# A change to a kernel

A Trainium2 kernel in raw Bass. Each change is traced through the code before it is run; then its result is given, and at the end why.

## The inputs

The reference program's inputs, by name, type and shape:

~~~text
L0_attn_x: float32 [16, 512, 256]
L0_attn_Wq: float32 [256, 256]
L0_attn_bq: float32 [256]
L0_attn_Wk: float32 [256, 256]
L0_attn_bk: float32 [256]
L0_attn_Wv: float32 [256, 256]
L0_attn_bv: float32 [256]
L0_attn_Wo: float32 [256, 256]
L0_ffn_router_w: float32 [8, 256]
L0_ffn_router_b: float32 [8]
L0_ffn_temperature: float32 [1]
L0_ffn_wg: float32 [8, 256, 512]
L0_ffn_wp: float32 [8, 256, 512]
L0_ffn_wo: float32 [8, 512, 256]
~~~

## The kernel

This version passes the check below. Parts that the changes do not touch are left out, as marked.

~~~python
from contextlib import ExitStack
import concourse.bass as bass
from concourse import mybir
ALU = mybir.AluOpType
ACT = mybir.ActivationFunctionType
AX_X = mybir.AxisListType.X
F32 = mybir.dt.float32
U32 = mybir.dt.uint32
BF16 = mybir.dt.bfloat16
P = 128
NEG = -1.0e9
LN_EPS = 1e-5
Q_PART = (0, 0, 1, 0, 2, 1)
K_PART = (0, 1, 0, 2, 0, 1)
PAIRS = len(Q_PART)
MISC = [
    ("q_proj", 1, 0, "act", "cur", (0, 1, 3, 4)),
    ("xn_cols", 0, 1, "act", "routed", (5,)),
    ("xn_cols", 1, 0, "act", "routed", (7,)),
    ("max_rows", 3, 1, "act", "prev", (7,)),
    ("k_proj", 1, 0, "act", "cur", (9, 11, 12, 13)),
    ("router", 0, 1, "dve", "routed", (10,)),
    ("out_rows", 1, 1, "dve", "prev", (13,)),
    ("v_proj", 0, 0, "dve", "cur", (16, 17, 19, 20)),
    ("col_sums", 0, 1, "act", "routed", (21,)),
    ("max_rows", 0, 1, "act", "cur", (24,)),
    ("out_rows", 2, 1, "dve", "prev", (27,)),
    ("v_proj", 1, 0, "dve", "cur", (29, 31, 33, 34)),
    ("col_sums", 1, 1, "act", "routed", (32,)),
    ("x_cols", 0, 1, "act", "next", (35,)),
    ("x_cols", 1, 0, "act", "next", (38,)),
    ("max_rows", 1, 1, "act", "cur", (38,)),
    ("out_rows", 3, 1, "dve", "prev", (40,)),
    ("q_proj", 0, 0, "act", "next", (41, 43, 44, 45)),
    ("col_sums", 2, 1, "act", "routed", (43,)),
    ("att_cols", 0, 1, "act", "prev", (46,)),
    ("k_proj", 0, 0, "act", "next", (47, 48, 49, 51)),
    ("att_cols", 1, 1, "act", "prev", (49,)),
    ("att_out", 0, 1, "dve", "prev", (52, 53, 55, 56)),
    ("ranks", 0, 0, "dve", "routed", (54,)),
    ("att_out", 1, 0, "dve", "prev", (57, 59, 60, 61)),
    ("max_rows", 2, 1, "act", "cur", (58,)),
    ("out_rows", 0, 1, "dve", "cur", (60,)),
]
def same_batch(arg):
    return arg < 3
def present(b, who):
    return {"cur": b < 16, "prev": 0 < b < 17, "next": b < 15, "routed": b > 1}[who]
def bank_of(name, arg):
    return next(bank for n, a, bank, _, _, _ in MISC if (n, a) == (name, arg))
def jobs_before(b, name, arg):
    n = 0
    for other, a, bank, _, who, _ in MISC:
        if (other, a) == (name, arg):
            return n
        if bank == bank_of(name, arg) and present(b, who):
            n += 1
    raise ValueError(name)
def jobs_in(b, bank):
    return sum(1 for _, _, bk, _, who, _ in MISC if bk == bank and present(b, who))
def filled(b, name, arg):
    bank = bank_of(name, arg)
    if isinstance(b, int):
        return sum(jobs_in(i, bank) for i in range(b)) + jobs_before(b, name, arg) + 1
    ahead = jobs_in(0, bank) + jobs_in(1, bank) - 2 * jobs_in(2, bank)
    return b * jobs_in(2, bank) + (ahead + jobs_before(2, name, arg) + 1)
def build(nc, x, Wq, bq, Wk, bk, Wv, bv, Wo, router_w, router_b, temperature, wg, wp, wo, out, dbg=None):
    B, N, E = x.shape
    H, D = 16, E // 16
    NE, _, FF = wg.shape
    KT = E // P
    TT = N // P
    GROUPS, GH = 4, 4
    STEP = GH * TT
    UNITS = GROUPS * STEP
    QROWS = PAIRS * D
    MASK_ROW = QROWS
    MAX_ROW = QROWS + 2
    SROWS = MAX_ROW + 3
    K_LAST, K_FIRST, MINUS, Q_FIRST, Q_LAST = range(5)
    BATCH_TILES = B * TT
    SCALE = float(D) ** -0.5
    J = BATCH_TILES
    TOP = 2
    REGION = B * N + P
    MIN_TILES = TOP * B * N // P
    NT = (TOP * B * N + NE * (P - 1)) // P
    ROW = E + 2
    ITERS = 3
    IOTAS = 9
    ROUTE_START = 12
    PERIOD = 11
    FT = FF // P
    assert out.shape[0] == B * N + P
    assert (B, TT, KT, H) == (16, 4, 2, 16)
    with ExitStack() as ctx:
        def sb(name, shape, dt):
            return ctx.enter_context(nc.sbuf_tensor(name, shape, dt))
        def psum(name, shape, dt):
            return ctx.enter_context(nc.psum_tensor(name, shape, dt))
        def sem(name):
            return ctx.enter_context(nc.semaphore(name))
# ... lines 103 to 111 left out
        xin = sb("xin", [P, TT, E], F32)
# ... lines 113 to 126 left out
        mxparts = sb("mxparts", [P, 2, TT, 3, GH], BF16)
# ... lines 128 to 148 left out
        sc = sb("sc", [P, TT, NE], F32)
        ex = sb("ex", [P, TT, NE], F32)
        row_red = sb("row_red", [P, TT], F32)
        row_log = sb("row_log", [P, TT], F32)
        col_red = sb("col_red", [P, 2, NE], F32)
        col_log = sb("col_log", [P, NE], F32)
        gates = sb("gates", [P, TT, NE], F32)
        match = sb("match", [P, TT, NE], F32)
        sel = sb("sel", [P, TOP, TT, NE], F32)
        chosen = sb("chosen", [P, TT + 1, NE], F32)
        topv = sb("topv", [P, TOP, TT], F32)
        slotf = sb("slotf", [P, TT, NE], F32)
        posf = sb("posf", [P, TOP, TT], F32)
# ... lines 162 to 190 left out
        slots_d = nc.dram_tensor("slots_scratch", (NE * REGION + (NT - MIN_TILES + 1) * P, ROW), F32, kind="Internal").ap()
# ... lines 192 to 208 left out
        s1_full, s1_read = sem("s1_full"), sem("s1_read")
# ... lines 210 to 214 left out
        job_read = [sem("job_read0"), sem("job_read1")]
        split_step = sem("split_step")
        parts_set = [sem("parts_set0"), sem("parts_set1")]
        msplit_step = sem("msplit_step")
        mhigh_set = sem("mhigh_set")
# ... lines 220 to 222 left out
        base_set = sem("base_set")
        base_stored = sem("base_stored")
        tinv_set = sem("tinv_set")
        less_row_max, row_exp_set = sem("less_row_max"), sem("row_exp_set")
        row_sum_set, row_log_set = sem("row_sum_set"), sem("row_log_set")
        part_max_set, col_max_set = sem("part_max_set"), sem("col_max_set")
        less_col_max, col_exp_set = sem("less_col_max"), sem("col_exp_set")
        balanced, gates_set = sem("balanced"), sem("gates_set")
        route_const = sem("route_const")
        iota_set = sem("iota_set")
        route_chain = sem("route_chain")
        dve_chain = sem("dve_chain")
        sel_set = sem("sel_set")
# ... lines 236 to 255 left out
        def is_reg(v):
            return not isinstance(v, int)
        def wait(eng, s, v):
            if is_reg(v) or v > 0:
                eng.wait_ge(s, v)
        def wait_apart(eng, s, v):
            wait(eng, s, v)
            if is_reg(v):
                eng.sem_inc(passed, 1)
        def here(b, who):
            return True if is_reg(b) else present(b, who)
        def over_batches(eng, body):
            for b in range(3):
                body(b)
            with eng.Fori(3, B - 1) as b:
                body(b)
            for b in range(B - 1, B + 2):
                body(b)
        def emptied(b, at, engine):
            return [(n, a) for n, a, _, e, who, places in MISC
                    if places[-1] + 1 == at and e == engine and here(b, who)]
        def wait_other(eng, sems, b, name, arg, bank):
            if bank_of(name, arg) != bank:
                wait(eng, sems[bank_of(name, arg)], filled(b, name, arg))
        def wait_job(eng, b, name, arg):
            wait(eng, job_full[bank_of(name, arg)], filled(b, name, arg))
        @block.tensor
        def _(pe):
            def mm(o, l, r, start=True, stop=True):
                return nc.tensor.matmul(o, l, r, start=start, stop=stop)
# ... lines 286 to 371 left out
            def score_max(b, g, s):
                n = b * UNITS + g * STEP + s
                h, t = GH * g + s // TT, s % TT
                if s == 0:
                    pe.wait_ge(stack_placed[g], (b + 1) * 16 * 2 * PAIRS)
                    if not is_reg(b) and b == 0:
                        pe.wait_ge(edges_placed, 16 * 7)
                wait(pe, s1_read, n - 1)
                mm(s1[:, s % 2, :], qst[0:MAX_ROW, h, t * P:(t + 1) * P], kst[0:MAX_ROW, h, :]).then_inc(s1_full, 1)
            def score_keys(b, g, u):
                n = b * UNITS + g * STEP + u
                h, t = GH * g + u % GH, u // GH
                if u == 0:
                    pe.wait_ge(max_placed[g], (b + 1) * 16 * 3)
                wait(pe, exp_done, n - {0: 1, 1: 4, 2: 4}.get(u, 3) + 1)
                mm(s2[:, u % 3, :], kst[0:SROWS, h, t * P:(t + 1) * P], qst[0:SROWS, h, :]).then_inc(s2_full, 1)
            def weigh_values(b, g, t):
                pe.wait_ge(exp_done, b * UNITS + g * STEP + GH * (t + 1))
                if t == 0:
                    wait(pe, o_read, b * GROUPS + g)
                    name = ("v_proj", g // 2)
                    vb = b
                    wait(pe, job_read[bank_of(*name)], filled(vb, *name))
                for j in range(GH):
                    last = mm(pv[32 * j:32 * j + 32, :], vau[:, t, GH * g + j, :], prob[:, t % 2, j, :],
                              t == 0, t == TT - 1)
                last.then_inc(pv_part, 1)
            def body(b):
                for step in range(GROUPS):
                    g2 = (step + 2) % GROUPS
                    b2 = b if step >= 2 else b - 1
                    g3 = (step + 1) % GROUPS
                    b3 = b if step >= 3 else b - 1
                    do2 = here(b, "cur" if step >= 2 else "prev")
                    do3 = here(b, "cur" if step >= 3 else "prev")
                    for s in range(STEP):
                        if here(b, "cur"):
                            score_max(b, step, s)
                        if do2:
                            score_keys(b2, g2, s)
                        if s == 2 and do3:
                            weigh_values(b3, g3, TT - 1)
                        if s in (6, 10, 14) and do2:
                            weigh_values(b2, g2, (s - 6) // 4)
                        for name, arg, _, _, who, places in MISC:
                            if STEP * step + s in places and here(b, who):
                                job(b, name, arg, places.index(STEP * step + s), len(places))
# ... lines 419 to 433 left out
            def turn_in(i):
                pe.wait_ge(tin_loaded, 16 * (i + 1))
                wait(pe, tinT_read, i)
                for e in range(KT):
                    last = nc.tensor.transpose(tile_t[:, e * P:(e + 1) * P], tin[:, e * P:(e + 1) * P], ident[:, :])
                last.then_inc(tinT_full, 1)
            def up(i, w, o, expert, full, read):
                pe.wait_ge(tinT_read, i + 1)
                wait(pe, read, i)
                for e in range(KT):
                    last = nc.tensor.matmul(o, tinT[:, e, :], w[:, bass.ds(expert * KT + e, 1), :],
                                            start=e == 0, stop=e == KT - 1)
                last.then_inc(full, 1)
            def turn_hidden(i):
                pe.wait_ge(h_set, i + 1)
                wait(pe, hT_read, i)
                for f in range(FT):
                    last = nc.tensor.transpose(tile_hT[:, f * P:(f + 1) * P], hsb[:, f * P:(f + 1) * P], ident[:, :])
                last.then_inc(hT_full, 1)
            def down(i, expert):
                pe.wait_ge(hT_read, i + 1)
                wait(pe, y_read, i)
                for f in range(FT):
                    last = nc.tensor.matmul(tile_y, hT[:, f, :], wos[:, bass.ds(expert * FT + f, 1), :],
                                            start=f == 0, stop=f == FT - 1)
                last.then_inc(y_full, 1)
# ... lines 460 to 485 left out
        def _(act):
            def copy(o, i):
                return nc.scalar.activation(o, i, ACT.Copy)
# ... lines 489 to 507 left out
            for e in range(KT):
                act.wait_ge(w_turned, 10 + e)
                copy(xc[:, e, :], s1[:, e, :]).then_inc(w_copied, 1)
            def project_out(qk, m, src, dst):
                scale = SCALE if qk == 0 else 1.0
                return nc.scalar.activation(dst, src, ACT.Identity, bias=bias[:, m, qk:qk + 1], scale=scale)
            for qk in range(2):
                act.wait_ge(w_turned, 12 + qk)
                project_out(qk, 0, misc[:, qk, :], qk32[:, qk, 0, :])
                project_out(qk, 0, misc[:, qk, :], parts[:, 0, qk, 0, :]).then_inc(w_copied, 1)
            def job(b, name, arg):
                bank = bank_of(name, arg)
# ... lines 520 to 538 left out
                elif name == "att_cols":
                    if is_reg(b) or b > 1:
                        wait_other(act, job_full, b - 1, "att_out", 1, bank)
                    last = copy(attc[:, arg, :], src)
                elif name == "xn_cols":
                    if is_reg(b) or b > 2:
                        wait_other(act, job_full, b - 1, "router", 0, bank)
                    last = copy(xnc[:, arg, :], src)
                elif name == "col_sums":
                    last = nc.scalar.activation(col_log[:, :], src[:, 0:NE], ACT.Ln)
                last.then_inc(job_read[bank], 1)
            def exps(b, g, u):
                n = b * UNITS + g * STEP + u
                t = u // GH
                act.wait_ge(s2_full, n + 1)
                if u % GH == 0:
                    wait(act, pv_part, (b * GROUPS + g) * TT + t - 1)
                nc.scalar.activation(prob[:, t % 2, u % GH, :], s2[:, u % 3, :], ACT.Exp).then_inc(exp_done, 1)
            def outputs(b, g):
                n = b * GROUPS + g
                act.wait_ge(pv_part, (n + 1) * TT)
                pg = (g - 1) % GROUPS
                pb = b if g else b - 1
                it = pb + 1 if pg else pb
                if is_reg(n) or n > 0:
                    wait(act, job_full[bank_of("out_rows", pg)], filled(it, "out_rows", pg))
                copy(o32[:, :], pv[:, :]).then_inc(o_read, 1)
            def route(n, at):
                at -= ROUTE_START
                it = at // PERIOD
                if 0 <= it < ITERS:
                    if at % PERIOD == 1:
                        act.wait_ge(less_row_max, n * ITERS + it + 1)
                        nc.scalar.activation(ex[:, :, :], sc[:, :, :], ACT.Exp).then_inc(row_exp_set, 1)
                    if at % PERIOD == 3:
                        act.wait_ge(row_sum_set, n * ITERS + it + 1)
                        nc.scalar.activation(row_log[:, :], row_red[:, :], ACT.Ln).then_inc(row_log_set, 1)
                    if at % PERIOD == 7:
                        act.wait_ge(less_col_max, n * ITERS + it + 1)
                        nc.scalar.activation(ex[:, :, :], sc[:, :, :], ACT.Exp).then_inc(col_exp_set, 1)
                elif at == PERIOD * ITERS + 1:
                    act.wait_ge(balanced, n + 1)
                    nc.scalar.activation(gates[:, :, :], sc[:, :, :], ACT.Exp).then_inc(gates_set, 1)
            def body(b):
                for step in range(GROUPS):
                    g2 = (step + 2) % GROUPS
                    b2 = b if step >= 2 else b - 1
                    g3 = (step + 1) % GROUPS
                    b3 = b if step >= 3 else b - 1
                    for s in range(STEP):
                        if here(b, "cur" if step >= 2 else "prev"):
                            exps(b2, g2, s)
                        if s == 3 and here(b, "cur" if step >= 3 else "prev"):
                            outputs(b3, g3)
                        if here(b, "routed"):
                            route(b - 2, STEP * step + s)
                        for name, arg in emptied(b, STEP * step + s, "act"):
                            job(b, name, arg)
            over_batches(act, body)
            def tile(i, first=False, last=False):
                if not last:
                    act.wait_ge(g_full, i + 1)
                    wait(act, h_set, i)
                    nc.scalar.activation(gsb[:, :], s1[:, 0, :], ACT.Relu).then_inc(g_read, 1)
                if not first:
                    act.wait_ge(hT_full, i)
                    wait(act, y_full, i - 1)
                    copy(hT[:, :, :], s2[:, 0, :].rearrange("p (f n) -> p f n", f=FT)).then_inc(hT_read, 1)
            tile(0, first=True)
            tile(1)
# ... lines 609 to 612 left out
        def _(dve):
            nc.vector.memset(vau[:, :, :, D:2 * D], 1.0).then_inc(const_set, 1)
            nc.vector.memset(nhalf[:, :], -0.5).then_inc(const_set, 1)
            tt, ts, red = nc.vector.tensor_tensor, nc.vector.tensor_scalar, nc.vector.tensor_reduce
            def along(a):
                return a.unsqueeze(2).broadcast_to([P, TT, NE])
            def per_expert(a):
                return a.unsqueeze(1).broadcast_to([P, TT, NE])
            def ln_statistics(which, src, b, tiles):
                if 0 in tiles:
                    wait(dve, ln_done[which], b * TT)
                for t in tiles:
                    nc.vector.bn_stats(stats[:, which, t, :], src[:, t, :]).then_inc(ln_stats[which], 1)
            def ln_means(which, b):
                for t in range(TT):
                    wait_apart(dve, ln_stats[which], b * TT + t + 1)
                    nc.vector.bn_aggr(mv[:, which, t, :], stats[:, which, t, :]).then_inc(ln_mean[which], 1)
            def ln_apply(which, dst, src, b, tiles):
                dve.wait_ge(ln_rstd[which], b + 1)
                for t in tiles:
                    nc.vector.tensor_scalar(dst[:, t, :], src[:, t, :], mv[:, which, t, 0:1], rstd[:, which, t:t + 1],
                                            ALU.subtract, ALU.mult).then_inc(ln_done[which], 1)
            def job(b, name, arg):
                bank = bank_of(name, arg)
# ... lines 637 to 645 left out
                elif name == "out_rows":
# ... lines 647 to 649 left out
                    if is_reg(b) or b > 1 or (arg, b) not in ((0, 0),):
                        wait(dve, job_read[bank_of("out_rows", pa)], filled(it, "out_rows", pa))
                    nc.vector.reciprocal(rden[:, :, :], rows[:, :, :, D]).then_inc(rden_set, 1)
                    dve.wait_ge(rden_set, bb * GROUPS + arg + 1)
                    if arg == 0 and (is_reg(bb) or bb > 0):
# ... lines 655 to 668 left out
                elif name == "ranks":
                    tt(slotf[:, :, :], src[:, 0:TT * NE].rearrange("p (t n) -> p t n", t=TT),
                       per_expert(next_slot[:, :]), ALU.add).then_inc(slotf_set, 1)
                    dve.wait_ge(slotf_set, b - 1)
                    last = tt(next_slot[:, :], next_slot[:, :], src[:, TT * NE:(TT + 1) * NE], ALU.add)
                last.then_inc(job_read[bank], 1)
            routed = [0]
            ROUTE_LINKS = 29
            def route(n, at):
                def link(ins):
                    routed[0] += 1
                    ins.then_inc(route_chain, 1)
                    dve.wait_ge(route_chain, n * ROUTE_LINKS + routed[0])
                at -= ROUTE_START
                if at == 0:
                    routed[0] = 0
                    wait(dve, job_read[bank_of("router", 0)], filled(n + 2, "router", 0))
                    link(ts(sc[:, :, :], sc[:, :, :], tinv[:, 0:1], None, ALU.mult))
                it = at // PERIOD
                if at % PERIOD == 0 and 0 < it <= ITERS:
                    wait(dve, job_read[bank_of("col_sums", it - 1)], filled(n + 2, "col_sums", it - 1))
                    last = tt(sc[:, :, :], sc[:, :, :], per_expert(col_log[:, :]), ALU.subtract)
                    if it < ITERS:
                        link(last)
                    else:
                        last.then_inc(balanced, 1)
                if 0 <= it < ITERS:
                    done = n * ITERS + it + 1
                    if at % PERIOD == 0:
                        link(red(row_red[:, :], sc[:, :, :], AX_X, ALU.max))
                        tt(sc[:, :, :], sc[:, :, :], along(row_red[:, :]), ALU.subtract).then_inc(less_row_max, 1)
                    if at % PERIOD == 2:
                        dve.wait_ge(row_exp_set, done)
                        red(row_red[:, :], ex[:, :, :], AX_X, ALU.add).then_inc(row_sum_set, 1)
                    if at % PERIOD == 4:
                        dve.wait_ge(row_log_set, done)
# ... lines 705 to 707 left out
                    if at % PERIOD == 6:
                        dve.wait_ge(col_max_set, done)
                        tt(sc[:, :, :], sc[:, :, :], per_expert(col_red[:, 1, :]), ALU.subtract).then_inc(less_col_max, 1)
                if at == 18:
                    wait(dve, srow_placed[1], 16 * TT * n)
                    nc.vector.tensor_copy(srow[:, 1, :, 0:E], srow[:, 0, :, 0:E]).then_inc(srow_set, 1)
                if at == 35:
                    dve.wait_ge(gates_set, n + 1)
                    link(red(row_red[:, :], gates[:, :, :], AX_X, ALU.add))
                    link(ts(row_red[:, :], row_red[:, :], 1e-8, None, ALU.add))
                    link(nc.vector.reciprocal(row_red[:, :], row_red[:, :]))
                    link(tt(gates[:, :, :], gates[:, :, :], along(row_red[:, :]), ALU.mult))
                if at in (36, 38):
                    c = (at - 36) // 2
                    if c:
                        link(nc.vector.scalar_tensor_tensor(out=gates[:, :, :], in0=sel[:, 0, :, :], scalar=-4.0,
                                                            in1=gates[:, :, :], op0=ALU.mult, op1=ALU.add))
                    link(red(topv[:, c, :], gates[:, :, :], AX_X, ALU.max))
                    link(tt(match[:, :, :], gates[:, :, :], along(topv[:, c, :]), ALU.is_equal))
                if at in (37, 39):
                    c = (at - 37) // 2
                    link(tt(match[:, :, :], match[:, :, :], per_expert(rev[:, :]), ALU.mult))
                    link(red(row_red[:, :], match[:, :, :], AX_X, ALU.max))
                    link(tt(sel[:, c, :, :], along(row_red[:, :]), per_expert(rev[:, :]), ALU.is_equal))
                if at == 40:
                    tt(chosen[:, 0:TT, :], sel[:, 0, :, :], sel[:, 1, :, :], ALU.add).then_inc(sel_set, 1)
                if at == 41:
                    link(tt(row_red[:, :], topv[:, 0, :], topv[:, 1, :], ALU.add))
                    link(ts(row_red[:, :], row_red[:, :], 1e-8, None, ALU.add))
                    link(nc.vector.reciprocal(row_red[:, :], row_red[:, :]))
                    tt(srow[:, :, :, E + 1], topv[:, :, :], row_red[:, :].unsqueeze(1).broadcast_to([P, TOP, TT]),
                       ALU.mult).then_inc(srow_set, 1)
                    ts(srow[:, :, :, E], srow[:, :, :, E], float(N), None, ALU.add).then_inc(srow_set, 1)
                if at == 44:
                    dve.wait_ge(slotf_set, n + 1)
                    link(tt(sel[:, :, :, :], sel[:, :, :, :],
                            slotf[:, :, :].unsqueeze(1).broadcast_to([P, TOP, TT, NE]), ALU.mult))
                    link(red(posf[:, :, :], sel[:, :, :, :], AX_X, ALU.add))
                    nc.vector.tensor_copy(sidx[:, :, :], posf[:, :, :]).then_inc(srow_set, 1)
                    assert routed[0] == ROUTE_LINKS
            def maxima(b, g, s):
                n = b * UNITS + g * STEP + s
                if s == 0:
                    wait(dve, mparts_set, b * GROUPS + g - 1)
                dve.wait_ge(s1_full, n + 1)
                nc.vector.tensor_reduce(mx[:, g % 2, s % TT, s // TT:s // TT + 1], s1[:, s % 2, :], AX_X, ALU.max)\
                    .then_inc(s1_read, 1)
            def body(b):
                for step in range(GROUPS):
                    for s in range(STEP):
                        if here(b, "cur"):
                            maxima(b, step, s)
                        at = (step, s)
                        if here(b, "next"):
                            if at == (0, 5):
                                dve.wait_ge(x_loaded, 16 * (b + 2))
                            if at in ((0, 5), (0, 7)):
                                ln_statistics(0, xin, b + 1, ((0, 1) if s == 5 else (2, 3)))
                            if at == (0, 9):
                                ln_means(0, b + 1)
                            if at in ((1, 7), (1, 11)):
                                ln_apply(0, xin, xin, b + 1, ((0, 1) if s == 7 else (2, 3)))
                        if here(b, "prev"):
                            if at in ((3, 10), (3, 15)):
                                i = (s - 10) // 5
                                wait(dve, job_read[bank_of("att_out", i)], filled(b, "att_out", i))
                                ln_statistics(1, xres, b - 1, (2 * i, 2 * i + 1))
                        if here(b, "routed"):
                            if at == (0, 0):
                                ln_means(1, b - 2)
                            if at == (0, 2):
                                if is_reg(b) or b > 2:
                                    dve.wait_ge(srow_placed[0], 16 * TT * (b - 2))
                                    dve.wait_ge(base_set, b - 2)
                                    wait(dve, job_full[bank_of("xn_cols", 1)], filled(b - 1, "xn_cols", 1))
                                ln_apply(1, xn, xres, b - 2, range(TT))
                        if here(b, "routed"):
                            route(b - 2, STEP * step + s)
                        for name, arg in emptied(b, STEP * step + s, "dve"):
                            job(b, name, arg)
# ... lines 788 to 793 left out
            dve.wait_ge(tinv_set, 1)
            nc.vector.reciprocal(tinv[:, :], tinv[:, :]).then_inc(tinv_set, 1)
            dve.wait_ge(tinv_set, 2)
            dve.wait_ge(iota_set, IOTAS)
            over_batches(dve, body)
            count = [0]
            def link(ins):
                count[0] += 1
                ins.then_inc(dve_chain, 1)
                dve.wait_ge(dve_chain, count[0])
            wait(dve, job_read[bank_of("ranks", 0)], filled(B + 1, "ranks", 0))
            link(ts(padf[:, :], next_slot[:, :], pidx[:, 0:1], None, ALU.add))
            nc.vector.tensor_copy(padu[:, :], padf[:, :]).then_inc(pads_set, 1)
            n_e = count1[:, :]
            link(tt(n_e, next_slot[0:1, :], regoff[0:1, :], ALU.subtract))
# ... lines 809 to 825 left out
            def turn_out(i):
                dve.wait_ge(tinT_full, i + 1)
                nc.vector.tensor_copy(meta[:, 0, :], tin[:, E:E + 2]).then_inc(meta_taken, 1)
                nc.vector.tensor_copy(tinT[:, :, :], s2[:, 2, 0:KT * P].rearrange("p (k n) -> p k n", k=KT))\
                    .then_inc(tinT_read, 1)
# ... lines 831 to 862 left out
        def _(pool):
# ... lines 864 to 876 left out
            def rsqrt(which, b):
                wait_apart(pool, ln_mean[which], TT * (b + 1))
                nc.gpsimd.tensor_scalar(varp[:, which, :], mv[:, which, :, 1], LN_EPS, None, ALU.add)\
                    .then_inc(ln_varp[which], 1)
                wait_apart(pool, ln_varp[which], b + 1)
                nc.gpsimd.tensor_tensor(rstd[:, which, :], varp[:, which, :], nhalf[:, :], ALU.pow)\
                    .then_inc(ln_rstd[which], 1)
            def split_rest(value, hi, mid, lo, left, step_sem, done, n):
                nc.gpsimd.tensor_tensor(left, value, hi, ALU.subtract).then_inc(step_sem, 1)
                wait_apart(pool, step_sem, 2 * n + 1)
                nc.gpsimd.tensor_copy(mid, left).then_inc(step_sem, 1)
                wait_apart(pool, step_sem, 2 * n + 2)
                nc.gpsimd.tensor_tensor(lo, left, mid, ALU.subtract).then_inc(done, 1)
            def split_qk(b, m, qk):
                n = 4 * b + 2 * m + qk
                if is_reg(n) or n > 0:
                    if qk == 1:
                        wait_apart(pool, parts_set[m], 2 * b + 1)
                    elif m == 1:
                        wait_apart(pool, parts_set[0], 2 * b + 2)
                    else:
                        wait_apart(pool, parts_set[1], 2 * b)
                hi, mid, lo = (parts[:, m, qk, i, :] for i in range(3))
                split_rest(qk32[:, qk, m, :], hi, mid, lo, rest[:, :], split_step, parts_set[m], n)
            def split_max(b, g):
                n = GROUPS * b + g
                value = mx[:, g % 2, :, :]
                hi, mid, lo = (mxparts[:, g % 2, :, i, :] for i in range(3))
                if is_reg(n) or n > 1:
                    pg, it = {0: (2, b - 1), 1: (3, b), 2: (0, b), 3: (1, b)}[g]
                    wait_apart(pool, job_full[bank_of("max_rows", pg)], filled(it, "max_rows", pg))
                wait_apart(pool, mparts_set, n)
                wait_apart(pool, s1_read, b * UNITS + STEP * (g + 1))
                nc.gpsimd.tensor_copy(hi, value).then_inc(mhigh_set, 1)
                wait_apart(pool, mhigh_set, n + 1)
                split_rest(value, hi, mid, lo, mxleft[:, :, :], msplit_step, mparts_set, n)
            pool.wait_ge(const_set, 2)
            rsqrt(0, 0)
            for qk in range(2):
                pool.wait_ge(w_copied, 12 + qk)
                split_qk(0, 0, qk)
            def scatter(n, c):
                if c == 0:
                    wait_apart(pool, srow_set, 4 * (n + 1))
                for t in range(TT):
                    nc.gpsimd.indirect_dma_start(slots_d, bass.IndirectOffsetOnAxis(ap=sidx[:, c, t:t + 1], axis=0),
                                                 srow[:, c, t, :], None).then_inc(srow_placed[c], 16)
            def body(b):
                for at in range(GROUPS * STEP):
                    if at == 1 and here(b, "routed"):
                        rsqrt(1, b - 2)
                    if at == 2 and here(b, "prev"):
                        split_max(b - 1, 3)
                    if at == 4 and here(b, "routed"):
                        wait_apart(pool, ln_done[1], TT * (b - 1))
                        nc.gpsimd.tensor_tensor(xres[:, :, :], xres[:, :, :], xn[:, :, :], ALU.add).then_inc(base_set, 1)
                    if at in (6, 18) and here(b, "cur"):
                        qk, name = ((0, "q_proj"), (1, "k_proj"))[(at - 6) // 12]
                        wait_apart(pool, job_read[bank_of(name, 1)], filled(b, name, 1))
                        split_qk(b, 1, qk)
                    if at == 13 and here(b, "next"):
                        rsqrt(0, b + 1)
                    if at in (17, 28, 39) and here(b, "routed"):
                        it = (at - ROUTE_START) // PERIOD
                        wait_apart(pool, part_max_set, (b - 2) * ITERS + it + 1)
                        nc.gpsimd.partition_all_reduce(col_red[:, 1, :], col_red[:, 0, :], P, bass.bass_isa.ReduceOp.max)\
                            .then_inc(col_max_set, 1)
                    if at in (22, 33, 51) and here(b, "cur"):
                        split_max(b, at // STEP - 1)
                    if at in (47, 53) and here(b, "next"):
                        qk, name = ((0, "q_proj"), (1, "k_proj"))[(at - 47) // 6]
                        wait_apart(pool, job_read[bank_of(name, 0)], filled(b, name, 0))
                        split_qk(b + 1, 0, qk)
                    if at in (57, 61) and here(b, "routed"):
                        scatter(b - 2, 0 if at == 57 else 1)
            nc.gpsimd.memset(ones[:, :], 1.0).then_inc(route_const, 1)
            nc.gpsimd.memset(padrow[:, :], 0.0).then_inc(route_const, 1)
# ... lines 954 to 968 left out
            for e in range(NE):
                nc.gpsimd.indirect_dma_start(slots_d, bass.IndirectOffsetOnAxis(ap=padu[:, e:e + 1], axis=0),
                                             padrow[:, :], None).then_inc(pad_placed, 16)
            def add(i):
                wait_apart(pool, y_read, i + 1)
                wait_apart(pool, y_read_meta, i + 1)
                wait_apart(pool, y_added, 16 * i)
                nc.gpsimd.indirect_dma_start(out, bass.IndirectOffsetOnAxis(ap=yidx[:, :], axis=0), ysb[:, :], None,
                                             compute_op=ALU.add).then_inc(y_added, 16)
            pool.wait_ge(base_stored, 16 * (B + 1))
            add(0)
# ... lines 980 to 983 left out
        def _(sp):
            def rows(t, b):
                return t[bass.ds(b * N, N), :].rearrange("(t p) e -> p t e", p=P)
# ... lines 987 to 1007 left out
            def place_stack(b, g):
                m, half = g // 2, g % 2
                wait_apart(sp, s2_full, (b - 1) * UNITS + (g + 1) * STEP)
                for qk, (dst, pick) in enumerate(((qst, Q_PART), (kst, K_PART))):
                    wait_apart(sp, parts_set[m], 2 * b + 1 + qk)
                    for c in range(PAIRS):
                        sp.dma_start(dst[c * D:(c + 1) * D, GH * g:GH * (g + 1), :],
                                     parts[64 * half:64 * half + 64, m, qk, pick[c], :]).then_inc(stack_placed[g], 16)
            def place_max(b, g):
                it = b + 1 if g == 3 else b
                wait_apart(sp, job_read[bank_of("max_rows", g)], filled(it, "max_rows", g))
                for i in range(3):
                    sp.dma_start(qst[MAX_ROW + i:MAX_ROW + i + 1, GH * g:GH * (g + 1), :],
                                 mrows[GH * i:GH * (i + 1), :]).then_inc(max_placed[g], 16)
            def body(b):
                if here(b, "next"):
                    if is_reg(b) or b > 0:
                        wait_apart(sp, job_full[bank_of("x_cols", 1)], filled(b - 1, "x_cols", 1))
                    else:
                        sp.wait_ge(w_turned, 11)
                    sp.dma_start(xin[:, :, :], rows(x_flat, b + 1)).then_inc(x_loaded, 16)
                if here(b, "cur"):
                    place_stack(b, 1)
                if here(b, "prev"):
                    place_max(b - 1, 3)
                if here(b, "routed"):
                    wait_apart(sp, base_set, b - 1)
                    sp.dma_start(rows(out, b - 2), xres[:, :, :]).then_inc(base_stored, 16)
                if here(b, "cur"):
                    place_stack(b, 2)
                    place_max(b, 0)
                if here(b, "prev"):
                    wait_apart(sp, base_stored, 16 * b)
                    sp.dma_start(xres[:, :, :], rows(x_flat, b - 1)).then_inc(xres_loaded, 16)
                if here(b, "cur"):
                    place_stack(b, 3)
                    place_max(b, 1)
                if here(b, "next"):
                    place_stack(b + 1, 0)
                if here(b, "cur"):
                    place_max(b, 2)
            place_stack(0, 0)
            sp.dma_start(wgs[:, :, :], wg.rearrange("n (k p) f -> p (n k) f", p=P)).then_inc(up_loaded, 16)
            sp.dma_start(wps[:, :, :], wp.rearrange("n (k p) f -> p (n k) f", p=P)).then_inc(up_loaded, 16)
            sp.wait_ge(iota_set, IOTAS)
            for i in range(8):
                sp.dma_start(slots_d[NE * REGION + i * P:NE * REGION + (i + 1) * P, :], padrow[:, :]).then_inc(beyond_placed, 16)
# ... lines 1055 to 1063 left out
            def load_tile(i):
                if is_reg(i) or i > 0:
                    wait_apart(sp, tinT_full, i)
                    wait_apart(sp, meta_taken, i)
                slot = sp.value_load(tabu[0:1, 0, bass.ds(i, 1)], min_val=0, max_val=slots_d.shape[0] - P)
                sp.dma_start(tin[:, :], slots_d[bass.ds(slot, P), :]).then_inc(tin_loaded, 16)
# ... lines 1070 to 1074 left out
_INS = ["x", "Wq", "bq", "Wk", "bk", "Wv", "bv", "Wo"]
_FFN = ["router_w", "router_b", "temperature", "wg", "wp", "wo"]
def kernel(**inputs):
# ... lines 1078 to 1083 left out
    for name in ["L0_attn_" + n for n in _INS] + ["L0_ffn_" + n for n in _FFN]:
        a = _np.ascontiguousarray(inputs[name])
        arrays[f"in_{name}"] = a
        args.append(nc.dram_tensor(f"in_{name}", a.shape, _mybir.dt.from_np(a.dtype), kind="ExternalInput").ap())
    shape = inputs["L0_attn_x"].shape
    tokens = shape[0] * shape[1]
    args.append(nc.dram_tensor("out_0", (tokens + P, shape[2]), _mybir.dt.float32, kind="ExternalOutput").ap())
# ... lines 1091 to 1094 left out
~~~

## The check

Each version is built for the chip and then run in the instruction-level simulator with its race detector on. The run must end, and the outputs must be finite and agree with the reference within bounds. A version can fail by a data race, a semaphore race, a deadlock, NaN or inf, wrong values, a read of memory that it has not written, or a refusal by the build. The simulator fills memory that was never written with NaN and refuses most reads of bytes that still belong to an earlier tile.

## Change 1, to the kernel above

~~~diff
--- before.py
+++ after.py
@@ -15,13 +15,13 @@
 PAIRS = len(Q_PART)
 MISC = [
     ("q_proj", 1, 0, "act", "cur", (0, 1, 3, 4)),
-    ("xn_cols", 0, 1, "act", "routed", (5,)),
+    ("max_rows", 3, 1, "act", "prev", (3,)),
+    ("xn_cols", 0, 1, "act", "routed", (6,)),
     ("xn_cols", 1, 0, "act", "routed", (7,)),
-    ("max_rows", 3, 1, "act", "prev", (7,)),
-    ("k_proj", 1, 0, "act", "cur", (9, 11, 12, 13)),
     ("router", 0, 1, "dve", "routed", (10,)),
+    ("k_proj", 1, 0, "act", "cur", (11, 12, 13, 15)),
     ("out_rows", 1, 1, "dve", "prev", (13,)),
-    ("v_proj", 0, 0, "dve", "cur", (16, 17, 19, 20)),
+    ("v_proj", 0, 0, "dve", "cur", (19, 20, 21, 23)),
     ("col_sums", 0, 1, "act", "routed", (21,)),
     ("max_rows", 0, 1, "act", "cur", (24,)),
     ("out_rows", 2, 1, "dve", "prev", (27,)),
@@ -29,18 +29,18 @@
     ("col_sums", 1, 1, "act", "routed", (32,)),
     ("x_cols", 0, 1, "act", "next", (35,)),
     ("x_cols", 1, 0, "act", "next", (38,)),
-    ("max_rows", 1, 1, "act", "cur", (38,)),
-    ("out_rows", 3, 1, "dve", "prev", (40,)),
+    ("out_rows", 3, 1, "dve", "prev", (38,)),
+    ("max_rows", 1, 1, "act", "cur", (40,)),
     ("q_proj", 0, 0, "act", "next", (41, 43, 44, 45)),
     ("col_sums", 2, 1, "act", "routed", (43,)),
     ("att_cols", 0, 1, "act", "prev", (46,)),
     ("k_proj", 0, 0, "act", "next", (47, 48, 49, 51)),
     ("att_cols", 1, 1, "act", "prev", (49,)),
-    ("att_out", 0, 1, "dve", "prev", (52, 53, 55, 56)),
-    ("ranks", 0, 0, "dve", "routed", (54,)),
-    ("att_out", 1, 0, "dve", "prev", (57, 59, 60, 61)),
-    ("max_rows", 2, 1, "act", "cur", (58,)),
-    ("out_rows", 0, 1, "dve", "cur", (60,)),
+    ("max_rows", 2, 1, "act", "cur", (52,)),
+    ("ranks", 0, 1, "dve", "routed", (54,)),
+    ("att_out", 0, 0, "dve", "prev", (54, 55, 56, 57)),
+    ("att_out", 1, 1, "dve", "prev", (57, 59, 60, 61)),
+    ("out_rows", 0, 0, "dve", "cur", (60,)),
 ]
 def same_batch(arg):
     return arg < 3
@@ -152,6 +152,7 @@
         row_log = sb("row_log", [P, TT], F32)
         col_red = sb("col_red", [P, 2, NE], F32)
         col_log = sb("col_log", [P, NE], F32)
+        col_sum = sb("col_sum", [P, 2, NE], F32)
         gates = sb("gates", [P, TT, NE], F32)
         match = sb("match", [P, TT, NE], F32)
         sel = sb("sel", [P, TOP, TT, NE], F32)
@@ -226,6 +227,7 @@
         less_row_max, row_exp_set = sem("less_row_max"), sem("row_exp_set")
         row_sum_set, row_log_set = sem("row_sum_set"), sem("row_log_set")
         part_max_set, col_max_set = sem("part_max_set"), sem("col_max_set")
+        col_log_set, col_inv_set = sem("col_log_set"), sem("col_inv_set")
         less_col_max, col_exp_set = sem("less_col_max"), sem("col_exp_set")
         balanced, gates_set = sem("balanced"), sem("gates_set")
         route_const = sem("route_const")
@@ -546,6 +548,9 @@
                     last = copy(xnc[:, arg, :], src)
                 elif name == "col_sums":
                     last = nc.scalar.activation(col_log[:, :], src[:, 0:NE], ACT.Ln)
+                    if arg == ITERS - 1:
+                        last.then_inc(col_log_set, 1)
+                        last = copy(col_sum[:, 0, :], src[:, 0:NE])
                 last.then_inc(job_read[bank], 1)
             def exps(b, g, u):
                 n = b * UNITS + g * STEP + u
@@ -576,7 +581,10 @@
                     if at % PERIOD == 7:
                         act.wait_ge(less_col_max, n * ITERS + it + 1)
                         nc.scalar.activation(ex[:, :, :], sc[:, :, :], ACT.Exp).then_inc(col_exp_set, 1)
-                elif at == PERIOD * ITERS + 1:
+                elif at == PERIOD * ITERS:
+                    act.wait_ge(col_log_set, n + 1)
+                    nc.scalar.activation(col_sum[:, 1, :], col_log[:, :], ACT.Exp, scale=-1.0).then_inc(col_inv_set, 1)
+                elif at == PERIOD * ITERS + 2:
                     act.wait_ge(balanced, n + 1)
                     nc.scalar.activation(gates[:, :, :], sc[:, :, :], ACT.Exp).then_inc(gates_set, 1)
             def body(b):
@@ -673,7 +681,7 @@
                     last = tt(next_slot[:, :], next_slot[:, :], src[:, TT * NE:(TT + 1) * NE], ALU.add)
                 last.then_inc(job_read[bank], 1)
             routed = [0]
-            ROUTE_LINKS = 29
+            ROUTE_LINKS = 31
             def route(n, at):
                 def link(ins):
                     routed[0] += 1
@@ -685,13 +693,16 @@
                     wait(dve, job_read[bank_of("router", 0)], filled(n + 2, "router", 0))
                     link(ts(sc[:, :, :], sc[:, :, :], tinv[:, 0:1], None, ALU.mult))
                 it = at // PERIOD
-                if at % PERIOD == 0 and 0 < it <= ITERS:
+                if at % PERIOD == 0 and 0 < it < ITERS:
                     wait(dve, job_read[bank_of("col_sums", it - 1)], filled(n + 2, "col_sums", it - 1))
-                    last = tt(sc[:, :, :], sc[:, :, :], per_expert(col_log[:, :]), ALU.subtract)
-                    if it < ITERS:
-                        link(last)
-                    else:
-                        last.then_inc(balanced, 1)
+                    link(tt(sc[:, :, :], sc[:, :, :], per_expert(col_log[:, :]), ALU.subtract))
+                if at == PERIOD * ITERS + 1:
+                    wait(dve, job_read[bank_of("col_sums", ITERS - 1)], filled(n + 2, "col_sums", ITERS - 1))
+                    dve.wait_ge(col_inv_set, n + 1)
+                    link(tt(col_sum[:, 1, :], col_sum[:, 0, :], col_sum[:, 1, :], ALU.mult))
+                    link(nc.vector.scalar_tensor_tensor(out=col_log[:, :], in0=col_sum[:, 1, :], scalar=-1.0,
+                                                        in1=col_log[:, :], op0=ALU.add, op1=ALU.add))
+                    tt(sc[:, :, :], sc[:, :, :], per_expert(col_log[:, :]), ALU.subtract).then_inc(balanced, 1)
                 if 0 <= it < ITERS:
                     done = n * ITERS + it + 1
                     if at % PERIOD == 0:
@@ -711,21 +722,21 @@
                 if at == 18:
                     wait(dve, srow_placed[1], 16 * TT * n)
                     nc.vector.tensor_copy(srow[:, 1, :, 0:E], srow[:, 0, :, 0:E]).then_inc(srow_set, 1)
-                if at == 35:
+                if at == 36:
                     dve.wait_ge(gates_set, n + 1)
                     link(red(row_red[:, :], gates[:, :, :], AX_X, ALU.add))
                     link(ts(row_red[:, :], row_red[:, :], 1e-8, None, ALU.add))
                     link(nc.vector.reciprocal(row_red[:, :], row_red[:, :]))
                     link(tt(gates[:, :, :], gates[:, :, :], along(row_red[:, :]), ALU.mult))
-                if at in (36, 38):
-                    c = (at - 36) // 2
+                if at in (37, 39):
+                    c = (at - 37) // 2
                     if c:
                         link(nc.vector.scalar_tensor_tensor(out=gates[:, :, :], in0=sel[:, 0, :, :], scalar=-4.0,
                                                             in1=gates[:, :, :], op0=ALU.mult, op1=ALU.add))
                     link(red(topv[:, c, :], gates[:, :, :], AX_X, ALU.max))
                     link(tt(match[:, :, :], gates[:, :, :], along(topv[:, c, :]), ALU.is_equal))
-                if at in (37, 39):
-                    c = (at - 37) // 2
+                if at in (38, 40):
+                    c = (at - 38) // 2
                     link(tt(match[:, :, :], match[:, :, :], per_expert(rev[:, :]), ALU.mult))
                     link(red(row_red[:, :], match[:, :, :], AX_X, ALU.max))
                     link(tt(sel[:, c, :, :], along(row_red[:, :]), per_expert(rev[:, :]), ALU.is_equal))
@@ -765,11 +776,11 @@
                                 ln_statistics(0, xin, b + 1, ((0, 1) if s == 5 else (2, 3)))
                             if at == (0, 9):
                                 ln_means(0, b + 1)
-                            if at in ((1, 7), (1, 11)):
-                                ln_apply(0, xin, xin, b + 1, ((0, 1) if s == 7 else (2, 3)))
+                            if at in ((1, 2), (1, 5)):
+                                ln_apply(0, xin, xin, b + 1, ((0, 1) if s == 2 else (2, 3)))
                         if here(b, "prev"):
-                            if at in ((3, 10), (3, 15)):
-                                i = (s - 10) // 5
+                            if at in ((3, 11), (3, 15)):
+                                i = (s - 11) // 4
                                 wait(dve, job_read[bank_of("att_out", i)], filled(b, "att_out", i))
                                 ln_statistics(1, xres, b - 1, (2 * i, 2 * i + 1))
                         if here(b, "routed"):
@@ -923,10 +934,10 @@
                                                  srow[:, c, t, :], None).then_inc(srow_placed[c], 16)
             def body(b):
                 for at in range(GROUPS * STEP):
+                    if at == 0 and here(b, "prev"):
+                        split_max(b - 1, 3)
                     if at == 1 and here(b, "routed"):
                         rsqrt(1, b - 2)
-                    if at == 2 and here(b, "prev"):
-                        split_max(b - 1, 3)
                     if at == 4 and here(b, "routed"):
                         wait_apart(pool, ln_done[1], TT * (b - 1))
                         nc.gpsimd.tensor_tensor(xres[:, :, :], xres[:, :, :], xn[:, :, :], ALU.add).then_inc(base_set, 1)
@@ -941,7 +952,7 @@
                         wait_apart(pool, part_max_set, (b - 2) * ITERS + it + 1)
                         nc.gpsimd.partition_all_reduce(col_red[:, 1, :], col_red[:, 0, :], P, bass.bass_isa.ReduceOp.max)\
                             .then_inc(col_max_set, 1)
-                    if at in (22, 33, 51) and here(b, "cur"):
+                    if at in (22, 33, 47) and here(b, "cur"):
                         split_max(b, at // STEP - 1)
                     if at in (47, 53) and here(b, "next"):
                         qk, name = ((0, "q_proj"), (1, "k_proj"))[(at - 47) // 6]
@@ -1042,10 +1053,9 @@
                 if here(b, "cur"):
                     place_stack(b, 3)
                     place_max(b, 1)
+                    place_max(b, 2)
                 if here(b, "next"):
                     place_stack(b + 1, 0)
-                if here(b, "cur"):
-                    place_max(b, 2)
             place_stack(0, 0)
             sp.dma_start(wgs[:, :, :], wg.rearrange("n (k p) f -> p (n k) f", p=P)).then_inc(up_loaded, 16)
             sp.dma_start(wps[:, :, :], wp.rearrange("n (k p) f -> p (n k) f", p=P)).then_inc(up_loaded, 16)
~~~

### Trace

1. The hunks, in order.
   - MISC: `max_rows 3` 7→3, `xn_cols 0` 5→6, `k_proj 1` to 11..15, `v_proj 0` to 19..23, `out_rows 3` 40→38, `max_rows 1` 38→40, `max_rows 2` 58→52. `ranks` goes to bank 1, `att_out 0` to bank 0 (54..57), `att_out 1` to bank 1, `out_rows 0` to bank 0.
   - New `col_sum` [P,2,NE] and semaphores `col_log_set`, `col_inv_set`.
   - ACT: the last `col_sums` job also copies the sums. A new Exp runs at route step 33, and the gates Exp moves to 35.
   - DVE: ROUTE_LINKS 31, the last subtraction moves to step 34, and the gate steps move to 36..40.
   - DVE: `ln_apply(0)` moves to 18 and 21, and `ln_statistics(1)` to 59 and 63.
   - Pool: `split_max(b-1,3)` moves 2→0 and `split_max(b,2)` 51→47.
   - SP: `place_max(b,2)` goes ahead of `place_stack(b+1,0)`.

2. Does `jobs_before`, which counts in MISC order, still match the order in which PE fills each bank?
   - Bank 0: q1 0-4, xn1 7, k1 11-15, v0 19-23, v1 29-34, x1 38, q0 41-45, k0 47-51, att_out0 54-57, out_rows0 60.
   - Bank 1: max3 3, xn0 6, router 10, out1 13, sums0 21, max0 24, out2 27, sums1 32, x0 35, out3 38, max1 40, sums2 43, attc0 46, attc1 49, max2 52, ranks 54, att_out1 57-61.
   - Both lists ascend and no accumulation group overlaps another in its bank, so no start flag lands inside an open group. At 57 the two `att_out` jobs use different banks.

3. Is each bank emptied before its next fill? A job is read at `places[-1] + 1`.
   - Bank 0: `att_out 0` is read at 58 before the fill at 60. `out_rows 0` is read at 61 before place 0 of the next batch.
   - Bank 1: `max_rows 3` is read at 4 before 6, `out_rows 3` at 39 before 40, `max_rows 2` at 53 before 54, `ranks` at 55 before 57, and `att_out 1` at 62 before place 3.
   - Every reader precedes the next filler in the programs. The body of PE's `job`, with its own waits, is left out.

4. Do waits that name a bank survive the swaps?
   - `ln_statistics` at 59 has i=(11-11)//4=0 and at 63 has i=(15-11)//4=1. DVE ran those jobs at 58 and 62, and the wait takes `bank_of("att_out", i)`.
   - `wait_other(act, job_full, b - 1, "att_out", 1, bank)` now sees equal banks and emits nothing. `att_cols` still waits for its own fill in bank 1, which lies above the count of the former `att_out 1`. The Trainium skill's page on TensorE says matmuls start and complete in program order, so both former `att_out` jobs have finished reading `attc`.
   - The final wait on `ranks` derives bank and count from the table.

5. Can the earlier `max_rows 3` deadlock? It needs `split_max(b-1,3)`, now Pool's first item in the body.
   - For b=1: `job_full` for `max_rows 1` of batch 0 (place 40), `mparts_set` 3 (Pool at 47), `s1_read` 64 (DVE at 63 of batch 0).
   - Pool's preceding items are `split_qk` at 47 and 53 and, from b=3 on, the scatters, which need only `srow_set`, complete at DVE place 56. At b=5 the same holds with 21 placed splits before n=19's turn; correction: `mparts_set` is 19 before n=19, which is exactly what `wait_apart(pool, mparts_set, n)` asks.
   - At b=16 the entry is present as "prev". Nothing in that chain needs PE past place 3.

6. Does `split_max(b,2)` at 47 block Pool?
   - It waits for `s1_read` b*64+48, which DVE gives at place 47. PE's scores at 47 need no Pool work of that place.
   - DVE reaches 47 through its wait at 46 on `col_inv_set` (ACT 45), fed by `col_sums 2` (PE 43), `col_exp_set` (ACT 41), `less_col_max` (DVE 40) and `col_max_set` (Pool 39). All are earlier.
   - `split_qk` follows it on Pool, and PE needs that stack only at the next batch. For `mx`, `maxima(b+1,0)` waits for `mparts_set` 4b+3, so bytes still being split are safe.

7. Does the SP reorder form a cycle or overwrite rows?
   - `place_max(b,2)` waits for ACT's read at 53, from PE 52, from Pool 47. None needs `place_stack(b+1,0)`.
   - The destination rows of group 2 were last read by `score_keys(b-1,2)`. `place_stack(b,2)`, earlier on SP, waited for `s2_full` (b-1)*64+48, which covers those reads.
   - PE at the next place 0 needs both `stack_placed[0]` and `max_placed[2]`, and both are reachable. The `max_rows` lines of ACT's job are left out; the order of placement 0,1,2,3 stays.

8. The earlier `ln_apply` at 18 needs `ln_rstd[0]` from Pool 13, which needs DVE's means at 9. Pool reaches 13 past `split_qk` at 6, fed by ACT at 5. Route at 18 comes after it on DVE and needs Pool 17, which does not wait for `ln_apply`. `k_proj 1` is read at 16, before Pool's wait at 18. `v_proj 0` is read by 24, before its use at 38. No cycle appears.

9. The new logarithm correction.
   - `col_sum[:,0]` is written by `copy` at ACT 44, whose completion carries `job_read`. `col_log_set` sits on the Ln, and the Exp waits for it at ACT 45, so the same-engine read has its semaphore. The Exp writes `col_sum[:,1]` and increments `col_inv_set` to n+1.
   - DVE at 46 waits for both. Each link waits for its own result, so `col_sum[:,1]` and `col_log` are read after they land. The arithmetic is log S + (S·exp(-log S) − 1), a Newton step, finite for positive S.
   - Could the next batch's ACT Ln overwrite `col_log` while DVE reads it? ACT waits for `balanced` at 47, on the final subtraction, before any later write of `col_log` or `col_sum`. That closes it. All operands are F32 in SBUF or ACT reads of PSUM, with legal shapes; the growth is small.

10. Link count: the old last subtraction was not a link, so the total is 29 + 2 = 31. For n=0 the assertion at step 44 sees 31, and later batches wait for 31n+k. The selection steps now run 37, 38, 39, 40. At 40, `sel[:,1]` is linked before the `chosen` statement, which follows it in the code. `ranks` on PE at 54 comes after DVE's place 52, and `slotf_set` at 55 precedes its wait at 56. The gates Exp at ACT 47 precedes DVE 48.

11. Every suspicion closes on printed lines. The riskiest new access is the DVE rewrite of `col_log`, closed by `col_inv_set` before it and `balanced` after it. The bank swap for `att_out` is next, closed by the derived counts and PE order. The forecast is a pass, with remaining risk in the hidden job bodies and expert phase.

Verdict before the run: it passes the check (chance of passing: 87 in 100).

### Result

The version failed with a data race.

~~~text
RaceCondition: Single-core race (core 0)
READ(mxparts) without proper synchronization with prior op WRITE(mxparts) which is Pool instruction #52, but this READ is only synchronized with Pool instructions through #50.
Prior Instruction I-6948 :  PL TensorCopy wait:S[s1_read]>=32 out=[dt.bfloat16@mxparts_set+48:[[96, 128], [12, 4], [1, 4]]] in=[dt.float32@mx_set+16:[[32, 128], [1, 16]]]  update:S[mhigh_set]++1
Current Instruction I-6950 :  PL TensorTensor wait:S[mhigh_set]>=2 out=[dt.float32@mxleft_set:[[16, 128], [1, 16]]] in=[dt.float32@mx_set+16:[[32, 128], [1, 16]], dt.bfloat16@mxparts_set+48:[[96, 128], [12, 4], [1, 4]]] op=AluOpType.subtract  update:S[msplit_step]++1
~~~

## Trying a fix

Both instructions in the message are in `split_max(0, 1)`. The prior copy waits for `s1_read` 32, which is STEP * (1 + 1), and writes at `mxparts_set+48`, slot g % 2 = 1. The reader waits for `mhigh_set` 2. The group comes from `at // STEP - 1`: place 22 gives 0, 33 gives 1, and 51 gave 2, but the changed place 47 gives 47 // 16 - 1 = 1. Group 1 is thus split twice, and the first split already raised `mhigh_set` to 2, so the repeat's wait does not cover its own copy; group 2 is never split. The repair tried here passes group 2 at place 47. An index into the places does so and keeps the split ahead of `split_qk`, where moving to 48 would put it behind. The printed place formulas (s - 11) // 4, (at - 47) // 6, (at - 37) // 2 and (at - 38) // 2 give the right indices.

~~~diff
--- before.py
+++ after.py
@@ -954,5 +954,5 @@
                             .then_inc(col_max_set, 1)
                     if at in (22, 33, 47) and here(b, "cur"):
-                        split_max(b, at // STEP - 1)
+                        split_max(b, (22, 33, 47).index(at))
                     if at in (47, 53) and here(b, "next"):
                         qk, name = ((0, "q_proj"), (1, "k_proj"))[(at - 47) // 6]
~~~

Places 22, 33 and 47 now give groups 0, 1 and 2, so each n occurs once and `mhigh_set` n + 1 needs the split's own copy. Group 2 waits for `s1_read` b * 64 + 48, given by DVE at place 47, and for `max_rows 0`, filled at 24; neither needs later Pool work. No count or space changes. The remaining risk is a second fault behind the first, in the left-out job bodies or the new correction. Chance of passing: 88 in 100.

The patched version passed the check.

The run confirms that passing group 2 at place 47 removes the race, and no second fault showed in the simulator; the patched version was not run on a chip. The patch cures the fault: each batch splits groups 0, 1 and 2 once, at the places the change chose. It adds no wait and takes back no line of the change, so the split stays ahead of `split_qk`.

## Why change 1 failed

The code decides this. A wait for at least a count orders a read behind its writer only if that writer's own increment, or one ordered after the write, is needed to reach the count. `wait_apart(pool, mhigh_set, n + 1)` meets this only while every n is passed once and in order.

Before the change the place 51 gave 51 // 16 - 1 = 2, so `split_max(b, at // STEP - 1)` ran once for each of groups 0, 1 and 2, and `split_max(b - 1, 3)` completed the order.

On a chip (not run), the reported pair starts at the same partition on the same Q7 cores, and the GPSIMD page's warning concerns different cores. The duplicate is still wrong: `maxima(b, 3)` needs only `mparts_set` 4b + 2, so it may overwrite `mx` under the second split, and group 2's maxima are never split. The printed lines do not settle how far outputs would move.

The trace in hindsight. Step 6 went wrong. It asked whether `split_max(b,2)` at 47 blocks Pool and gave its wait as `s1_read` b*64+48. It took group 2 from the old place 51 without evaluating `split_max(b, at // STEP - 1)`, which the diff prints as context directly under `if at in (22, 33, 47)`. Evaluating it gives a threshold of b*64+32.

Step 1 had already written "`split_max(b,2)` 51→47", and step 7 built on it with "from Pool 47". The split of group 2 that these steps place there does not exist in the failing version. Step 6's closing claim that bytes still being split are safe is false there too: the second split of group 1 reads `mx[:, 1]`, which `maxima(b, 3)` may overwrite.

Step 5's check was muddled: "21 placed splits before n=19's turn" is false, and its correction to 19 is right. Its `mparts_set` totals come out right only because the duplicate increments as often as the missing call would have, which hid the fault from a count of increments.

Step 11's claim that every suspicion closes on printed lines fails with step 6: the printed index expression was never evaluated at 47.

Step 9's arithmetic and waits for `col_log` hold, and the patched version keeps them.

To carry over. When a schedule place is moved and the body derives a group or index from it, evaluate that expression at every new place. Check that each group occurs exactly once, because a duplicate with an old index waits for counts already reached.
